# A change to a kernel

A Trainium2 kernel in Tile for eight cores. Each change is traced through the code before it is run; then its result is given, and at the end why.

## The inputs

From the reference program:

~~~python
kernel_name = 'mk_flamingo_gated_d1_seqx_r8_b3f39c'
~~~

The reference program's inputs, by name, type and shape, before any split over the cores:

~~~text
x: bfloat16 [16, 128, 256]
ctx_2048: bfloat16 [16, 128, 256]
g_xattn: bfloat16 [1]
g_ffn: bfloat16 [1]
L0_xattn_ssm_kernel: bfloat16 [16, 256]
L0_xattn_D: bfloat16 [16]
L0_ffn_w_router: bfloat16 [256, 32]
L0_ffn_corr_bias: bfloat16 [32]
L0_ffn_gate_w: bfloat16 [32, 256, 176]
L0_ffn_up_w: bfloat16 [32, 256, 176]
L0_ffn_down_w: bfloat16 [32, 176, 256]
L0_ffn_sh_gate_w: bfloat16 [256, 352]
L0_ffn_sh_up_w: bfloat16 [256, 352]
L0_ffn_sh_down_w: bfloat16 [352, 256]
~~~

## The kernel

This version passes the check below.

~~~python
import numpy as np
import concourse.bass as bass
from concourse import mybir
from concourse.kernels.custom_comms.operand import get_peer_info
from concourse.libnrt import PhysicalAddress, logical_to_physical_core_id
dt = mybir.dt
ALU = mybir.AluOpType
ACT = mybir.ActivationFunctionType
AX = mybir.AxisListType
ET = mybir.EngineType
F32, F32R, BF16, F16, I32 = dt.float32, dt.float32r, dt.bfloat16, dt.float16, dt.int32
E, M, H = 32, 176, 256
EPS = 1e-5
SKIP = 64
ALLC = ("core_a", "core_b", "hbm")
def input_shard_spec():
    return {
        "x": (None, ALLC, None),
        "ctx_2048": (None, ALLC, None),
        "L0_xattn_ssm_kernel": (ALLC, None),
        "L0_xattn_D": (ALLC,),
    }
def sub(ap, offset, dims):
    return bass.AP(ap.tensor, ap.offset + offset, [list(ap.ap[0])] + [list(d) for d in dims])
NSPEC, NSURE = 4, 3
def constants():
    import ml_dtypes
    eye = np.eye(128, dtype=np.float32)
    first = np.concatenate([eye, eye[:, ::-1]], axis=1)
    asc = np.broadcast_to(1 + np.arange(E, dtype=np.float32), (128, E))
    col = np.arange(128, dtype=np.float32)[:, None]
    second = np.concatenate([asc, col, 1 + col], axis=1)
    return first.astype(ml_dtypes.bfloat16), second.astype(ml_dtypes.bfloat16)
def kernel(tc, ins, outs):
    with tc.manual_schedule():
        emit(tc, ins, outs)
MORE = ((3,), (4,), (5,), (6,), (7,), (8, 9), (10, 11))
GROUPS = ((1, 2), (3, 4), (5, 6), (7,))
def emit(tc, ins, outs):
    nc = tc.nc
    x, ctx = ins["x"], ins["ctx_2048"]
    out = outs[0]
    c1_np, c2_np = constants()
    c1_d = nc.inline_tensor(c1_np, name="consts1")
    c2_d = nc.inline_tensor(c2_np, name="consts2")
    gats = [nc.dram_tensor(f"gathered{g[0]}", [16, 16 * len(g), 256], BF16) for g in GROUPS]
    with (
        tc.sbuf_pool(name="const", bufs=1) as cp,
        tc.sbuf_pool(name="wts", bufs=1) as wp,
        tc.sbuf_pool(name="work", bufs=1) as sp,
        tc.sbuf_pool(name="ring", bufs=4) as rp,
        tc.psum_pool(name="big", bufs=4) as pg,
        tc.psum_pool(name="small", bufs=2) as pt,
        tc.psum_pool(name="accs", bufs=1) as pa,
    ):
        kpad = cp.tile([2, 384], BF16, name="kpad")
        nc.vector.memset(kpad[:, 0:127], 0.0)
        nc.vector.memset(kpad[:, 383:384], 0.0)
        warm = cp.tile([128, 512], BF16, name="warm")
        nc.vector.memset(warm[:], 0.0)
        epsc = cp.tile([128, 1], F32, name="epsc")
        nc.vector.memset(epsc[:], EPS)
        c1 = cp.tile([128, 256], BF16, name="c1")
        c2 = cp.tile([128, E + 2], BF16, name="c2")
        xs = sp.tile([128, 2, 256], BF16, name="xs")
        xr = sp.tile([128, 2, 256], BF16, name="xr")
        cs = sp.tile([128, 2, 256], BF16, name="cs")
        nc.sync.dma_start(out=c1[:], in_=c1_d[:, :])
        nc.sync.dma_start(out=cs[:], in_=ctx.rearrange("b (g r) l -> (b g) r l", r=2))
        nc.sync.dma_start(out=kpad[:, 127:383], in_=ins["L0_xattn_ssm_kernel"][:, :])
        nc.sync.dma_start(out=xs[:], in_=x.rearrange("b (g r) l -> (b g) r l", r=2))
        gx = cp.tile([128, 1], BF16, name="gx")
        nc.gpsimd.dma_start(out=gx[:], in_=ins["g_xattn"][:].partition_broadcast(128))
        bias = cp.tile([128, E], BF16, name="bias")
        nc.gpsimd.dma_start(out=bias[:], in_=ins["L0_ffn_corr_bias"][:].partition_broadcast(128))
        dsk = cp.tile([128, 2], BF16, name="dsk")
        nc.gpsimd.dma_start(out=dsk[:], in_=ins["L0_xattn_D"][:].partition_broadcast(128))
        idb, flip = c1[:, 0:128], c1[:, 128:256]
        asc, col0, col1 = c2[:, 0:E], c2[:, E:E + 1], c2[:, E + 1:E + 2]
        hank = cp.tile([128, 2, 256], BF16, name="hank")
        toep = [[cp.tile([128, 128], F32R, name=f"toep{h}{o}") for o in range(2)] for h in range(2)]
        for h in range(2):
            src = kpad[h:h + 1, :]
            nc.sync.dma_start(out=hank[:, h], in_=bass.AP(src.tensor, src.offset, [list(src.ap[0]), [1, 128], [1, 256]]))
        nc.sync.dma_start(out=c2[:], in_=c2_d[:, :])
        wr = cp.tile([128, 2, E], BF16, name="wr")
        gf = cp.tile([128, 1], BF16, name="gf")
        nc.sync.dma_start(out=gf[:], in_=ins["g_ffn"][:].partition_broadcast(128))
        nc.sync.dma_start(out=wr[:], in_=ins["L0_ffn_w_router"].rearrange("(p k) e -> p k e", k=2))
        for h in range(2):
            nc.sync.dma_start(out=xr[:, h], in_=x[:, 8 * h:8 * h + 8, :])
        def warmup(n):
            for _ in range(n):
                w_ = pg.tile([128, 512], F32, name="gu")
                nc.tensor.matmul(w_[:], warm[:, 0:128], warm[:], start=True, stop=True)
        tg = cp.tile([128, 1], F32, name="tg")
        nc.scalar.preload_act_table_set("abs_reciprocal_sqrt_and_small")
        warmup(4)
        kt = [sp.tile([128, 256], BF16, name=f"kt{c}") for c in range(2)]
        qt = [sp.tile([128, 256], F32, name=f"qt{c}") for c in range(2)]
        ex = cp.tile([128, 3], F32, name="ex")
        base = cp.tile([128, 1], F32, name="base")
        onem = cp.tile([128, 128], BF16, name="onem")
        nc.vector.memset(onem[:], 1.0)
        comb = sp.tile([128, 2, 128], BF16, name="comb")
        nc.vector.memset(comb[:], 0.0)
        tgx = cp.tile([128, 1], F32, name="tgx")
        nc.gpsimd.memset(base[:], float(np.exp(2.0)))
        idh = cp.tile([128, 128], F16, name="idh")
        nc.gpsimd.tensor_copy(idh[:], idb)
        nc.gpsimd.tensor_scalar(ex[:, 0:1], gx[:], 30.0, None, ALU.min)
        nc.gpsimd.tensor_tensor(ex[:, 0:1], base[:], ex[:, 0:1], ALU.pow)
        bm = sp.tile([128, 8], BF16, name="bm")
        bi = sp.tile([128, 8], dt.uint32, name="bi")
        idf = cp.tile([128, 128], F32, name="idf")
        nc.vector.tensor_copy(idf[:], idb)
        nc.vector.max(bm[:], bias[:])
        nc.vector.max_index(bi[:], bm[:], bias[:])
        def transposed(dst, src, dtype, ident):
            tp = pt.tile([128, 2, 2, 128], dtype, name="tp")
            for c in range(2):
                for r in range(2):
                    nc.tensor.transpose(tp[:, c, r], src[:, r, 128 * c:128 * c + 128], ident)
            for c in range(2):
                nc.scalar.copy(dst[c][:].rearrange("s (p r) -> s r p", r=2), tp[:, c])
        transposed(kt, cs, BF16, idb)
        warmup(3)
        mv = sp.tile([128, 2, 2], F32, name="mv")
        for r in range(2):
            st = sp.tile([128, 6], F32, name=f"st{r}")
            nc.vector.bn_stats(st[:], xs[:, r])
            nc.vector.bn_aggr(mv[:, r], st[:])
        rs = sp.tile([128, 2], F32, name="rs")
        dI = [cp.tile([128, 128], BF16, name=f"dI{h}") for h in range(2)]
        dskf = cp.tile([128, 2], F32, name="dskf")
        nc.scalar.copy(dskf[:], dsk[:])
        for h in range(2):
            nc.scalar.activation(dI[h][:], idb, ACT.Copy, scale=dskf[:, h:h + 1])
        nc.scalar.activation(rs[:].unsqueeze(2), mv[:, :, 1:2], ACT.Abs_reciprocal_sqrt, bias=epsc[:])
        ns = 2 * NSPEC
        kvs = [[[sp.tile([128, 512], F32R, name=f"kv{h}{c}{n}") for n in range(2)] for c in range(2)] for h in range(2)]
        def head_cols(t, c, h):
            return t[c][:].rearrange("s (b h i) -> s b h i", h=2, i=8)[:, :, h]
        def make_kv(eng, h, c, n):
            k3 = head_cols(kt, c, h)
            eng.tensor_tensor(
                kvs[h][c][n][:].rearrange("p (i b j) -> p i b j", i=4, j=8),
                k3.rearrange("p b i -> p i b")[:, 4 * n:4 * n + 4].unsqueeze(3).broadcast_to([128, 4, 16, 8]),
                k3.unsqueeze(1).broadcast_to([128, 4, 16, 8]),
                ALU.mult,
            )
        make_kv(nc.vector, 0, 0, 0)
        for h, c, n in ((0, 1, 1), (0, 1, 0), (1, 0, 1), (1, 1, 1), (1, 1, 0)):
            make_kv(nc.gpsimd, h, c, n)
        q = sp.tile([128, 2, 256], F32, name="q")
        for r in range(2):
            nc.vector.tensor_scalar(q[:, r], xs[:, r], mv[:, r, 0:1], rs[:, r:r + 1], ALU.subtract, ALU.mult)
        nc.vector.tensor_scalar(ex[:, 1:2], ex[:, 0:1], 1.0, None, ALU.add)
        make_kv(nc.vector, 0, 0, 1)
        nc.vector.reciprocal(ex[:, 2:3], ex[:, 1:2])
        def flipped(h):
            tt = pt.tile([128, 256], F32, name="tp")
            nc.tensor.matmul(tt[:, 0:128], idb, dI[h][:], start=True, stop=False)
            nc.tensor.matmul(tt[:, 0:128], flip, hank[:, h, 0:128], start=False, stop=True)
            nc.tensor.matmul(tt[:, 128:256], flip, hank[:, h, 128:256], start=True, stop=True)
            return tt
        def finish_toep(h, tt):
            for o in range(2):
                nc.scalar.copy(toep[h][o][:], tt[:, 128 * o:128 * o + 128])
        ys, ps = {}, {}
        def conv(h, t, ns=(0, 1)):
            for n in ns:
                y = pg.tile([128, 512], F32, name="gu")
                for s in range(t + 1):
                    nc.tensor.matmul(y[:], toep[h][t - s][:], kvs[h][s][n][:], start=(s == 0), stop=(s == t))
                ys[h, t, n] = y
        def times_q(h, t, n, via_pool=False):
            if (h, t) not in ps:
                ps[h, t] = sp.tile([128, 1024], F32R, name=f"p{h}{t}")
            y, p = ys[h, t, n], ps[h, t]
            q3 = head_cols(qt, t, h).rearrange("p b i -> p i b")[:, 4 * n:4 * n + 4]
            eng = nc.vector
            if via_pool:
                yc = sp.tile([128, 512], F32, name=f"yc{h}{t}{n}")
                nc.scalar.copy(yc[:], y[:])
                y, eng = yc, nc.gpsimd
            eng.tensor_tensor(
                p[:, 512 * n:512 * n + 512].rearrange("p (i b j) -> p i b j", i=4, j=8),
                y[:].rearrange("p (i b j) -> p i b j", i=4, j=8),
                q3.unsqueeze(3).broadcast_to([128, 4, 16, 8]),
                ALU.mult,
            )
        x1p = [pa.tile([128, 256], F32, name=f"x1p{h}") for h in range(2)]
        def sum_heads(h, t, n):
            for i in range(4 * n, 4 * n + 4):
                nc.tensor.matmul(x1p[h][:, 128 * t:128 * t + 128], ps[h, t][:, 128 * i:128 * i + 128], idr[:], start=False, stop=((h, t, i) in ((0, 1, 7), (1, 0, 3))))
        def residual(h):
            nc.tensor.matmul(x1p[h][:], idb, xr[:, h], start=True, stop=False)
        finish_toep(0, flipped(0))
        conv(0, 0, (0,))
        make_kv(nc.vector, 1, 0, 0)
        nc.vector.scalar_tensor_tensor(tgx[:], ex[:, 0:1], -1.0, ex[:, 2:3], ALU.add, ALU.mult)
        qp = pt.tile([128, 2, 2, 128], F32, name="tp")
        for r in range(2):
            for c in range(2):
                nc.tensor.transpose(qp[:, c, r], q[:, r, 128 * c:128 * c + 128], idf[:])
        for c in range(2):
            nc.scalar.copy(qt[c][:].rearrange("s (p r) -> s r p", r=2), qp[:, c])
        tt1 = flipped(1)
        conv(0, 0, (1,))
        finish_toep(1, tt1)
        times_q(0, 0, 0)
        idr = cp.tile([128, 128], F32R, name="idr")
        nc.scalar.activation(idr[:], idb, ACT.Copy, scale=tgx[:])
        why = "slots past the last used pair hold an index out of bounds on purpose: their load is skipped"
        def registers(engine, ap):
            return nc.values_load_multi_w_load_instructions(ap, engines=(engine,), skip_runtime_bounds_check_because=why)[1]
        def load_pair(name, slots, pool_slots, pool_rows, late=None, pool_late=None):
            g_ = wp.tile([128, 2, 2, M], BF16, name=f"gw{name}")
            u_ = wp.tile([128, 2, 2, M], BF16, name=f"uw{name}")
            d_ = wp.tile([128, 3, H], BF16, name=f"dw{name}")
            down_rows = (((4, 0, 112, 0, slice(0, 112)), (3, 0, 64, 1, slice(112, 176))), ((2, 64, 128, 1, slice(0, 64)), (1, 0, 112, 2, slice(64, 176))))
            for s in range(2):
                def downs(eng, o, on_pool, s=s):
                    src = ins["L0_ffn_down_w"][bass.ds(o, 1)].rearrange("e m h -> (e m) h")
                    for need, lo, hi, b, rows in down_rows[s]:
                        if (pool_rows >= need) == on_pool:
                            eng.dma_start(out=d_[lo:hi, b], in_=src[rows], bounds_check="skip_entire_dma")
                def pool_downs(s=s, downs=downs):
                    downs(nc.gpsimd, pool_slots()[s], True)
                o = slots[s]
                for t_, nm_ in ((g_, "L0_ffn_gate_w"), (u_, "L0_ffn_up_w")):
                    src = ins[nm_][bass.ds(o, 1)].rearrange("e (p k) m -> (e p) (k m)", k=2)
                    nc.sync.dma_start(out=t_[:, s].rearrange("p k m -> p (k m)"), in_=src, bounds_check="skip_entire_dma")
                if late is None:
                    downs(nc.sync, o, False)
                else:
                    late.append(lambda o=o, downs=downs: downs(nc.sync, o, False))
                if pool_rows and pool_late is None:
                    pool_downs()
                elif pool_rows:
                    pool_late.append(pool_downs)
            return g_, u_, d_
        late = []
        def load_spec(lo, hi):
            for c in range(lo, hi):
                spec.append(load_pair(f"s{c}", spec_slots[2 * c:2 * c + 2], None, 0, late))
        spec = []
        spec_slots = registers(ET.SP, bi[0:1, 0:ns])
        load_spec(0, 1)
        shg = wp.tile([128, 2, 352], BF16, name="shg")
        shu = wp.tile([128, 2, 352], BF16, name="shu")
        shd = wp.tile([128, 3, H], BF16, name="shd")
        nc.sync.dma_start(out=shg[:], in_=ins["L0_ffn_sh_gate_w"].rearrange("(p k) m -> p k m", k=2))
        nc.sync.dma_start(out=shu[:], in_=ins["L0_ffn_sh_up_w"].rearrange("(p k) m -> p k m", k=2))
        load_spec(1, 2)
        for b, (o, w) in enumerate(((0, 112), (112, 128), (240, 112))):
            nc.sync.dma_start(out=shd[0:w, b], in_=ins["L0_ffn_sh_down_w"][o:o + w])
        load_spec(2, NSPEC)
        for downs in late:
            downs()
        conv(0, 1, (1, 0))
        residual(0)
        residual(1)
        times_q(0, 0, 1)
        times_q(0, 1, 1, via_pool=True)
        times_q(0, 1, 0)
        conv(1, 0, (0,))
        sum_heads(0, 0, 0)
        conv(1, 0, (1,))
        conv(1, 1, (1,))
        conv(1, 1, (0,))
        sum_heads(0, 0, 1)
        times_q(1, 0, 1, via_pool=True)
        times_q(1, 0, 0)
        times_q(1, 1, 1)
        times_q(1, 1, 0)
        sum_heads(0, 1, 0)
        sum_heads(0, 1, 1)
        def fold(eng, h, t):
            p = ps[h, t]
            eng.tensor_tensor(p[:, 0:512], p[:, 0:512], p[:, 512:1024], ALU.add)
        fold(nc.gpsimd, 1, 0)
        fold(nc.vector, 1, 1)
        xn = sp.tile([128, 2, 256], F16, name="xn")
        xnt = sp.tile([128, 2, 256], F16, name="xnt")
        rs2 = [sp.tile([128, 1], F32, name=f"rs2{h}") for h in range(2)]
        mv2 = [sp.tile([128, 2], F32, name=f"mv2{h}") for h in range(2)]
        def norm_stats(h):
            st = sp.tile([128, 6], F32, name=f"st2{h}")
            nc.vector.bn_stats(st[:], x1p[h][:])
            nc.vector.bn_aggr(mv2[h][:], st[:])
            nc.scalar.activation(rs2[h][:], mv2[h][:, 1:2], ACT.Abs_reciprocal_sqrt, bias=epsc[:])
        def norm_apply(h):
            nc.vector.tensor_scalar(xn[:, h], x1p[h][:], mv2[h][:, 0:1], rs2[h][:], ALU.subtract, ALU.mult)
        def norm_transpose(h):
            tp = pt.tile([128, 2, 128], F16, name="tp")
            for k in range(2):
                nc.tensor.transpose(tp[:, k], sub(xn[:], h * 256 + k, [[2, 128]]), idh[:])
            return tp
        lg = pt.tile([128, 2, E], F32, name="tp")
        def logits(h):
            for k in range(2):
                nc.tensor.matmul(lg[:, h], xnt[:, k, 128 * h:128 * h + 128], wr[:, k], start=(k == 0), stop=(k == 1))
        halves = [(w, lambda g, k, o=o, w=w: (shg, shu)[g][:, k, o:o + w]) for o, w in ((0, 112), (112, 128), (240, 112))]
        halves.append((112, lambda g, k: spec[0][g][:, 0, k, 0:112]))
        first_gu = []
        def gate_up_half(n, h):
            w, lhs = halves[n]
            if h == 0:
                first_gu.append(pg.tile([128, 512], F32, name="gu"))
            for f, g in ((128 * h, 0), (256 + 128 * h, 1)):
                for k in range(2):
                    nc.tensor.matmul(first_gu[n][0:w, f:f + 128], lhs(g, k), xnt[:, k, 128 * h:128 * h + 128], start=(k == 0), stop=(k == 1), skip_group_check=True)
        def middle(eng_copy, wts, pool, name):
            mids = []
            for g in range(2):
                m_ = pool.tile([128, 2, 2, 64], BF16, name=f"{name}{g}")
                eng_copy(m_[:], sub(wts[g][:], 112, [[176, 2], [240, 2], [1, 64]]))
                mids.append(m_)
            return mids
        smid = [middle(nc.scalar.copy, spec[0], sp, "smid0")]
        norm_stats(0)
        norm_apply(0)
        sum_heads(1, 1, 0)
        sum_heads(1, 0, 0)
        warmup(1)
        tp0 = norm_transpose(0)
        nc.scalar.copy(xnt[:, :, 0:128], tp0[:])
        norm_stats(1)
        warmup(2)
        logits(0)
        for n in range(3):
            gate_up_half(n, 0)
        nc.scalar.preload_act_table_set("silu_and_others")
        nc.scalar.activation(tg[:], gf[:], ACT.Tanh)
        norm_apply(1)
        tp1 = norm_transpose(1)
        nc.vector.tensor_copy(xnt[:, :, 128:256], tp1[:])
        gate_up_half(3, 0)
        logits(1)
        for n in range(4):
            gate_up_half(n, 1)
        bif = sp.tile([128, ns], F32, name="bif")
        nc.gpsimd.tensor_copy(bif[:], bi[:, 0:ns])
        colf = cp.tile([128, 2], F32, name="colf")
        nc.gpsimd.tensor_copy(colf[:], c2[:, E:E + 2])
        eqs = sp.tile([128, ns], F32, name="eqs")
        nc.gpsimd.tensor_scalar(eqs[:], bif[:], colf[:, 0:1], None, ALU.is_equal)
        seen = sp.tile([128, ns], F32, name="seen")
        nc.gpsimd.tensor_copy(seen[:, 0:1], eqs[:, 0:1])
        for s in range(1, ns):
            nc.gpsimd.tensor_tensor(seen[:, s:s + 1], seen[:, s - 1:s], eqs[:, s:s + 1], ALU.add)
        sels = sp.tile([128, ns], BF16, name="sels")
        nc.gpsimd.tensor_copy(sels[:, 0:1], eqs[:, 0:1])
        fresh = sp.tile([128, ns], F32, name="fresh")
        nc.gpsimd.tensor_scalar(fresh[:, 1:ns], seen[:, 0:ns - 1], 0.0, None, ALU.is_equal)
        nc.gpsimd.tensor_tensor(sels[:, 1:ns], eqs[:, 1:ns], fresh[:, 1:ns], ALU.mult)
        taken = cp.tile([128, E], BF16, name="taken")
        nc.gpsimd.tensor_scalar(taken[:], idb[:, 0:E], seen[:, ns - 1:ns], -256.0 * SKIP, ALU.mult, ALU.mult)
        htg = cp.tile([128, 1], F32, name="htg")
        nc.gpsimd.tensor_scalar(htg[:], tg[:], 0.5, None, ALU.mult)
        smid += [middle(nc.gpsimd.tensor_copy, spec[c], sp, f"smid{c}") for c in range(1, NSPEC - 1)]
        gaps = [g[:, :, :] for g in gats]
        with tc.collective(replica_groups=[list(range(8))], shared_outs=gaps, sems=len(GROUPS)) as cc:
            th = sp.tile([128, 2, E], F32, name="th")
            nc.scalar.activation(th[:], lg[:], ACT.Tanh, scale=0.5)
            sc = sp.tile([128, 2, E], F32, name="sc")
            nc.gpsimd.tensor_scalar(sc[:], th[:], htg[:, 0:1], htg[:, 0:1], ALU.mult, ALU.add)
            def gate_up(w, lhs):
                gu = pg.tile([128, 512], F32, name="gu")
                for f, g in ((0, 0), (256, 1)):
                    for k in range(2):
                        nc.tensor.matmul(gu[0:w, f:f + 256], lhs(g, k), xnt[:, k], start=(k == 0), stop=(k == 1))
                return gu
            def silu(gu, w, name=None):
                sil = sp.tile([128, 256], BF16, name=name) if name else rp.tile([128, 256], BF16, name="sil")
                nc.scalar.activation(sil[0:w], gu[0:w, 0:256], ACT.Silu)
                return sil
            def gated(gu, w, pool, name, sil=None):
                sil = silu(gu, w) if sil is None else sil
                a = pool.tile([128, 256], BF16, name=name)
                nc.vector.tensor_tensor(a[0:w], gu[0:w, 256:512], sil[0:w], ALU.mult)
                between(1)
                return a
            def gated_off_vector(gu, w, name, scale=None):
                sil = rp.tile([128, 256], BF16, name="sil")
                nc.scalar.activation(sil[0:w], gu[0:w, 0:256], ACT.Silu)
                up = rp.tile([128, 256], BF16, name="up")
                if scale is None:
                    nc.scalar.copy(up[0:w], gu[0:w, 256:512])
                else:
                    nc.scalar.activation(up[0:w], gu[0:w, 256:512], ACT.Copy, scale=scale[0:w])
                a = sp.tile([128, 256], BF16, name=name)
                nc.gpsimd.tensor_tensor(a[0:w], up[0:w], sil[0:w], ALU.mult)
                return a
            def down_mm(a, w, rows, last=False):
                for h in range(2):
                    nc.tensor.matmul(x1p[h][:], a[0:w, 128 * h:128 * h + 128], rows, start=False, stop=last, skip_group_check=True)
            def flush(queue, keep):
                while len(queue) > keep:
                    down_mm(*queue.pop(0))
            def pair_blocks(wts, mid):
                g_, u_, d_ = wts
                raw = (g_, u_)
                return (
                    (112, lambda g, k: raw[g][:, 0, k, 0:112], ((0, 112, 0),), d_[0:112, 0]),
                    (112, lambda g, k: raw[g][:, 1, k, 64:176], ((0, 112, 1),), d_[0:112, 2]),
                    (128, lambda g, k: mid[g][:, k].rearrange("p s m -> p (s m)"), ((0, 64, 0), (64, 128, 1)), d_[:, 1]),
                )
            def combine_rows(selectors):
                cbp = pt.tile([128, 2, 256], F32, name="tp")
                for s in range(2):
                    nc.tensor.matmul(cbp[:, s], selectors[s].broadcast_to([128, 128]), combT[:], start=True, stop=True)
                cbs = rp.tile([128, 2, 256], BF16, name="cbs")
                nc.scalar.copy(cbs[:], cbp[:])
                return cbs
            def weigh(a, mults, cbs, a2):
                for lo, hi, s in mults:
                    nc.vector.tensor_tensor(a2[lo:hi], a[lo:hi], cbs[lo:hi, s], ALU.mult)
                between(1)
                return a2
            pending, early = [], []
            for b, (o, w) in enumerate(((0, 112), (112, 128), (240, 112))):
                a = gated_off_vector(first_gu[b], w, f"sha{b}", tg[:])
                pending.append((a, w, shd[0:w, b]))
            blocks = [pair_blocks(spec[c], smid[c]) for c in range(2)]
            w, lhs, mults, rows = blocks[0][0]
            early.append((gated_off_vector(first_gu[3], w, "ea0"), w, mults, rows))
            early_gu = [gate_up(*blocks[0][b][0:2]) for b in (1, 2)]
            early_sil = [silu(early_gu[b - 1], blocks[0][b][0], f"sila{b}") for b in (1, 2)]
            sfc = sp.tile([128, 2, E], F32, name="sfc")
            nc.vector.scalar_tensor_tensor(sfc[:], bias[:].unsqueeze(1).broadcast_to([128, 2, E]), 2.0, th[:], ALU.mult, ALU.add)
            s4 = sfc[:].rearrange("p h (g f) -> p (h g) f", f=4)
            pr = sp.tile([128, 16, 6], F32, name="pr")
            nc.vector.tensor_tensor(pr[:, :, 0:3], s4[:, :, 0:3], s4[:, :, 1:4], ALU.add)
            nc.vector.tensor_tensor(pr[:, :, 3:5], s4[:, :, 0:2], s4[:, :, 2:4], ALU.add)
            nc.vector.tensor_tensor(pr[:, :, 5:6], s4[:, :, 0:1], s4[:, :, 3:4], ALU.add)
            gs = sp.tile([128, 16], F32, name="gs")
            nc.vector.tensor_reduce(gs[:], pr[:], AX.X, ALU.max)
            m8 = sp.tile([128, 2, 8], F32, name="m8")
            for h in range(2):
                nc.vector.max(m8[:, h], gs[:, 8 * h:8 * h + 8])
            low = sp.tile([128, 16], F32, name="low")
            nc.vector.tensor_tensor(low[:].rearrange("p (h g) -> p h g", h=2), gs[:].rearrange("p (h g) -> p h g", h=2), m8[:, :, 3:4].broadcast_to([128, 2, 8]), ALU.is_lt)
            mk = sp.tile([128, 2, E], F32, name="mk")
            nc.vector.scalar_tensor_tensor(mk[:].rearrange("p h (g f) -> p (h g) f", f=4), low[:].unsqueeze(2).broadcast_to([128, 16, 4]), -1e30, s4, ALU.mult, ALU.add)
            m6 = sp.tile([128, 2, 8], F32, name="m6")
            for h in range(2):
                nc.vector.max(m6[:, h], mk[:, h])
            use = sp.tile([128, 2, E], BF16, name="use")
            nc.vector.tensor_tensor(use[:], mk[:], m6[:, :, 5:6].broadcast_to([128, 2, E]), ALU.is_ge)
            nc.vector.tensor_tensor(comb[:, :, 0:E], use[:], sc[:], ALU.mult)
            combT = sp.tile([128, 256], BF16, name="combT")
            key = sp.tile([128, 4, E], F32, name="key")
            val = sp.tile([128, E], F32, name="val")
            sel = sp.tile([128, E], BF16, name="sel")
            offs = sp.tile([1, E], I32, name="offs")
            miss = sp.tile([1, E], F32, name="miss")
            num = sp.tile([1, 1], F32, name="num")
            isact = sp.tile([1, E], F32, name="isact")
            numi = sp.tile([1, 1], I32, name="numi")
            routed_w = []
            def load_range(lo, hi, later=None):
                slots = registers(ET.SP, offs[0:1, 2 * lo:2 * hi])
                on_pool = []
                def pool_slots(c):
                    if not on_pool:
                        on_pool.extend(registers(ET.Pool, offs[0:1, 2 * lo:2 * hi]))
                    return on_pool[2 * (c - lo):2 * (c - lo) + 2]
                for c in range(lo, hi):
                    routed_w.append(load_pair(c, slots[2 * (c - lo):2 * (c - lo) + 2], lambda c=c: pool_slots(c), 4 - c % 2, pool_late=later))
            def slots_of(lo, hi):
                p = nc.gpsimd
                n = (hi - lo) // 2
                v2 = val[0:1, lo:hi].rearrange("p (c s) -> p s c", s=2)
                m = miss[:, lo // 2:hi // 2]
                o2 = offs[:, lo:hi].rearrange("p (c s) -> p s c", s=2)
                sure = min(n, max(0, NSURE - lo // 2))
                if sure:
                    p.tensor_scalar(m[:, 0:sure], v2[:, 0, 0:sure], 0.0, None, ALU.is_equal)
                if sure < n:
                    p.tensor_scalar(m[:, sure:n], v2[:, 0, sure:n], 0.0, float(SKIP), ALU.is_equal, ALU.mult)
                less = sp.tile([1, 2, n], F32, name=f"less{lo}")
                p.tensor_scalar(less[:], v2, -1.0, 0.0, ALU.add, ALU.max)
                p.tensor_tensor(less[:], less[:], m.unsqueeze(1).broadcast_to([1, 2, n]), ALU.add)
                p.tensor_copy(o2, less[:])
            pool_loads = []
            def pool_part():
                for f in pool_loads:
                    f()
            def later_rounds():
                v = nc.vector
                yield lambda: (v.scalar_tensor_tensor(key[:, 0], oc[:], 0.0, asc, ALU.is_gt, ALU.mult), nc.gpsimd.tensor_scalar(isact[:], key[0:1, 0], 0.0, None, ALU.is_gt))
                yield lambda: (v.max(val[:, 0:8], key[:, 0]), slots_of(0, 8), load_range(0, 4, pool_loads))
                yield lambda: (v.tensor_reduce(num[:], isact[:], AX.X, ALU.add), nc.gpsimd.tensor_copy(numi[:], num[:]))
                yield lambda: v.match_replace(key[:, 1], val[:, 0:8], key[:, 0], 0.0)
                yield lambda: v.max(val[:, 8:16], key[:, 1])
                yield lambda: v.match_replace(key[:, 2], val[:, 8:16], key[:, 1], 0.0)
                yield lambda: (v.max(val[:, 16:24], key[:, 2]), slots_of(8, 24), load_range(4, 6, pool_loads),
                               nc.gpsimd.tensor_scalar(sel[:, 0:24], val[:, 0:24], colf[:, 1:2], None, ALU.is_equal), pool_part(), load_rare())
            def load_rare():
                n = nc.values_load(numi[0:1, 0:1], engines=(ET.SP, ET.Pool), min_val=0, max_val=E, skip_runtime_bounds_check_because="a count of experts")
                with tc.If(n > 12, preferred_fallthrough_block=False):
                    load_range(6, 8)
                    with tc.If(n > 16, preferred_fallthrough_block=False):
                        load_range(8, 12)
            todo = iter(())
            def between(n):
                for _ in range(n):
                    op = next(todo, None)
                    if op is not None:
                        op()
            def next_gate(b):
                wb, lhs, mb, rb = blocks[1][b]
                gu = gate_up(wb, lhs)
                return gu, silu(gu, wb, f"silc{b}")
            def weigh_early(b):
                a, w, mults, rows = early[b]
                return weigh(a, mults, cba, sp.tile([128, 256], BF16, name=f"eb{b}")), w, rows
            def gate_next(b, gu, sil):
                wb, lhs, mb, rb = blocks[1][b]
                return gated(gu, wb, sp, f"ec{b}", sil), wb, mb, rb
            gs0 = next_gate(0)
            flush(pending, 2)
            tpc = pt.tile([128, 2, 128], BF16, name="tp")
            for h in range(2):
                nc.tensor.transpose(tpc[:, h], comb[:, h], idb)
            nc.vector.tensor_copy(combT[:].rearrange("p (h t) -> p h t", h=2), tpc[:])
            gs1 = next_gate(1)
            for b in (1, 2):
                w, lhs, mults, rows = blocks[0][b]
                early.append((gated(early_gu[b - 1], w, sp, f"ea{b}", early_sil[b - 1]), w, mults, rows))
            cba = combine_rows([sels[:, s:s + 1] for s in range(2)])
            flush(pending, 1)
            after = [gate_next(0, *gs0)]
            gs2 = next_gate(2)
            pending.append(weigh_early(0))
            cbb = combine_rows([sels[:, 2 + s:3 + s] for s in range(2)])
            flush(pending, 1)
            after.append(gate_next(1, *gs1))
            pending.append(weigh_early(1))
            oc = pt.tile([128, E], F32, name="tp")
            nc.tensor.matmul(oc[:], onem[:], taken[:], start=True, stop=False)
            for h in range(2):
                nc.tensor.matmul(oc[:], onem[:], use[:, h], start=False, stop=(h == 1))
            todo = later_rounds()
            first = gate_up(*pair_blocks(spec[2], smid[2])[0][0:2])
            first = first, silu(first, 112)
            after.append(gate_next(2, *gs2))
            pending.append(weigh_early(2))
            flush(pending, 2)
            def hint(n):
                if n < len(MORE):
                    tc.mark_branch_hint_location(f"more{n}", hint="LikelyTaken", engines=(ET.PE, ET.Activation, ET.DVE))
            for b, (a, w, mults, rows) in enumerate(after):
                a2 = weigh(a, mults, cbb, sp.tile([128, 256], BF16, name=f"ed{b}"))
                if b == 0:
                    cbs = combine_rows([sels[:, 4 + s:5 + s] for s in range(2)])
                flush(pending, 2)
                pending.append((a2, w, rows))
            def slot(c):
                return [sel[:, 2 * c + s:2 * c + 1 + s] for s in range(2)]
            def run_pair(name, wts, mid, queue, cbs, following, keep_tiles=False, first=None):
                if first is None:
                    first = gate_up(*pair_blocks(wts, mid)[0][0:2])
                    first = first, silu(first, 112)
                gu0, sil0 = first
                mid = mid or middle(nc.scalar.copy, wts, rp, "mid")
                blks = pair_blocks(wts, mid)
                nxt = None
                for b, (w, lhs, mults, rows) in enumerate(blks):
                    a = gated(gu0, w, rp, "a", sil0) if b == 0 else gated(gate_up(w, lhs), w, rp, "a")
                    a2 = weigh(a, mults, cbs, sp.tile([128, 256], BF16, name=f"a2_{name}_{b}") if keep_tiles else rp.tile([128, 256], BF16, name="a2"))
                    flush(queue, 2)
                    queue.append((a2, w, rows))
                    if b == 1 and following:
                        nxt = combine_rows(following)
                return nxt
            def routed(c, queue, cbs, more, keep_tiles=False):
                return run_pair(c, routed_w[c], None, queue, cbs, slot(c + 1) if more else None, keep_tiles)
            for c in range(2, NSPEC):
                if c == NSPEC - 1:
                    between(99)
                cbs = run_pair(f"s{c}", spec[c], smid[c] if c < NSPEC - 1 else None, pending, cbs, [sels[:, 2 * c + 2 + s:2 * c + 3 + s] for s in range(2)] if c + 1 < NSPEC else slot(0), first=first if c == 2 else None)
            nexp = nc.values_load(numi[0:1, 0:1], engines=(ET.PE, ET.Activation, ET.DVE), min_val=0, max_val=E, skip_runtime_bounds_check_because="a count of experts")
            fin = [sp.tile([128, 256], BF16, name=f"fin{h}") for h in range(2)]
            for c in range(NSURE):
                if c == NSURE - 2:
                    hint(0)
                cbs = routed(c, pending, cbs, c + 1 < NSURE, c == NSURE - 1)
            between(99)
            def end(queue):
                flush(queue, 0)
                nc.scalar.copy(fin[0][:], x1p[0][:])
                nc.vector.tensor_copy(fin[1][:], x1p[1][:])
            def rest(n, queue):
                if n == len(MORE):
                    end(queue)
                    return
                with tc.If(nexp > 2 * MORE[n][0], preferred_fallthrough_block=False, label=f"more{n}") as cmp:
                    hint(n + 1)
                    mine = list(queue)
                    c0 = MORE[n][0]
                    cb = combine_rows([sel[:, 2 * c0 + s:2 * c0 + 1 + s] for s in range(2)])
                    for c in MORE[n]:
                        cb = routed(c, mine, cb, c != MORE[n][-1], True)
                    rest(n + 1, mine)
                with cmp.Else():
                    end(list(queue))
            rest(0, pending)
            for arm in tc.SwitchCoreId([ET.Pool, ET.SP, ET.Activation], n=128):
                chip = arm.logical - arm.logical % 8
                def peer(r):
                    return PhysicalAddress.from_phys(logical_to_physical_core_id(chip + r))
                def mask(r):
                    return get_peer_info(peer(r), peer(0)).peer_dma_mask
                r = arm.logical % 8
                if r:
                    to = peer(0)
                    n = [r in g for g in GROUPS].index(True)
                    for h in range(2):
                        row = 16 * (r - GROUPS[n][0]) + 8 * h
                        cc.remote_dma(gaps[n][:, row:row + 8, :], fin[h][:], remote_sem=cc.sems[n], pid=to.pnc, routing_id=to.rid, dma_engine_mask=mask(r))
                else:
                    nc.scalar.dma_start(out=out[:, 0:8, :], in_=fin[0][:])
                    nc.sync.dma_start(out=out[:, 8:16, :], in_=fin[1][:])
                    cc.wait_entry_barrier(synchronizes=[])
                    for n, g in enumerate(GROUPS):
                        cc.wait_inc(cc.sems[n], sum(2 * mask(k).bit_count() for k in g), acquire=[gaps[n]])
                        (nc.scalar if n % 2 else nc.sync).dma_start(out=out[:, 16 * g[0]:16 * g[-1] + 16, :], in_=gaps[n])
~~~

## The check

Each version is built for the chip and then run in the instruction-level simulator with its race detector on. The run must end, and the outputs must be finite and agree with the reference within bounds. A version can fail by a data race, a semaphore race, a deadlock, NaN or inf, wrong values, a read of memory that it has not written, or a refusal by the build. The simulator fills memory that was never written with NaN and refuses most reads of bytes that still belong to an earlier tile. Tile gives a tile its slot at its first write; tiles of one tag take their slots in the order in which the code first writes them, while other ready work may be reordered; a deadlock over slots is found when the kernel is built. The race detector takes semaphore waits and drains, with what follows from them, as order. Queue order serves between TensorE's matmuls and transposes, except in the row-tile case below; on another engine it does not order a compute instruction's write after an earlier compute instruction's read, whatever the distance. It also counts as data races, when nothing orders them, two engines on one PSUM bank and 32-partition quadrant, reads included; two matmuls from different row tiles of one tiling mode into one bank and quadrant; and two Pool instructions in which different Q7 cores both read or both write the same 16 partitions, the cores being counted from each operand's start partition. A wait on an engine's compute instruction covers its earlier compute instructions. Most reads of SBUF or PSUM bytes last written under another tensor's name are refused, padding included.

## Change 1, to the kernel above

~~~diff
--- before.py
+++ after.py
@@ -492,18 +492,38 @@
             def later_rounds():
                 v = nc.vector
                 yield lambda: (v.scalar_tensor_tensor(key[:, 0], oc[:], 0.0, asc, ALU.is_gt, ALU.mult), nc.gpsimd.tensor_scalar(isact[:], key[0:1, 0], 0.0, None, ALU.is_gt))
-                yield lambda: (v.max(val[:, 0:8], key[:, 0]), slots_of(0, 8), load_range(0, 4, pool_loads))
+                yield lambda: (v.max(val[:, 0:8], key[:, 0]), slots_of(0, 8), load_range(0, 1, pool_loads))
                 yield lambda: (v.tensor_reduce(num[:], isact[:], AX.X, ALU.add), nc.gpsimd.tensor_copy(numi[:], num[:]))
                 yield lambda: v.match_replace(key[:, 1], val[:, 0:8], key[:, 0], 0.0)
                 yield lambda: v.max(val[:, 8:16], key[:, 1])
                 yield lambda: v.match_replace(key[:, 2], val[:, 8:16], key[:, 1], 0.0)
-                yield lambda: (v.max(val[:, 16:24], key[:, 2]), slots_of(8, 24), load_range(4, 6, pool_loads),
-                               nc.gpsimd.tensor_scalar(sel[:, 0:24], val[:, 0:24], colf[:, 1:2], None, ALU.is_equal), pool_part(), load_rare())
+                yield lambda: (v.max(val[:, 16:24], key[:, 2]), nc.gpsimd.tensor_scalar(sel[:, 0:24], val[:, 0:24], colf[:, 1:2], None, ALU.is_equal), slots_of(8, 24))
+            rowsb = sp.tile([24, 256], BF16, name="rowsb")
+            cbd = {}
+            def send_rows(lo, hi):
+                t_ = wp.tile([128, 2 * (hi - lo), 256], BF16, name=f"cb{lo}")
+                src = rowsb[2 * lo:2 * hi, :]
+                pitch = list(src.ap[0])
+                nc.sync.dma_start(out=t_[:].rearrange("p s t -> s p t"), in_=bass.AP(src.tensor, src.offset, [pitch, [0, 128], [1, 256]]))
+                for c in range(lo, hi):
+                    cbd[c] = t_[:, 2 * (c - lo):2 * (c - lo) + 2]
+            def later_loads():
+                rows = pt.tile([24, 256], F32, name="tp")
+                nc.tensor.matmul(rows[:], sel[:, 0:24], combT[:], start=True, stop=True)
+                nc.scalar.copy(rowsb[:], rows[:])
+                send_rows(1, 3)
+                load_range(1, 4, pool_loads)
+                send_rows(3, 6)
+                load_range(4, 6, pool_loads)
+                pool_part()
+                load_rare()
             def load_rare():
                 n = nc.values_load(numi[0:1, 0:1], engines=(ET.SP, ET.Pool), min_val=0, max_val=E, skip_runtime_bounds_check_because="a count of experts")
                 with tc.If(n > 12, preferred_fallthrough_block=False):
+                    send_rows(6, 8)
                     load_range(6, 8)
                     with tc.If(n > 16, preferred_fallthrough_block=False):
+                        send_rows(8, 12)
                         load_range(8, 12)
             todo = iter(())
             def between(n):
@@ -561,7 +581,7 @@
                 pending.append((a2, w, rows))
             def slot(c):
                 return [sel[:, 2 * c + s:2 * c + 1 + s] for s in range(2)]
-            def run_pair(name, wts, mid, queue, cbs, following, keep_tiles=False, first=None):
+            def run_pair(name, wts, mid, queue, cbs, following, keep_tiles=False, first=None, hook=None):
                 if first is None:
                     first = gate_up(*pair_blocks(wts, mid)[0][0:2])
                     first = first, silu(first, 112)
@@ -574,21 +594,23 @@
                     a2 = weigh(a, mults, cbs, sp.tile([128, 256], BF16, name=f"a2_{name}_{b}") if keep_tiles else rp.tile([128, 256], BF16, name="a2"))
                     flush(queue, 2)
                     queue.append((a2, w, rows))
+                    if b == 0 and hook:
+                        hook()
                     if b == 1 and following:
                         nxt = combine_rows(following)
                 return nxt
-            def routed(c, queue, cbs, more, keep_tiles=False):
-                return run_pair(c, routed_w[c], None, queue, cbs, slot(c + 1) if more else None, keep_tiles)
+            def routed(c, queue, cbs, keep_tiles=False):
+                run_pair(c, routed_w[c], None, queue, cbs, None, keep_tiles)
             for c in range(2, NSPEC):
                 if c == NSPEC - 1:
                     between(99)
-                cbs = run_pair(f"s{c}", spec[c], smid[c] if c < NSPEC - 1 else None, pending, cbs, [sels[:, 2 * c + 2 + s:2 * c + 3 + s] for s in range(2)] if c + 1 < NSPEC else slot(0), first=first if c == 2 else None)
+                cbs = run_pair(f"s{c}", spec[c], smid[c] if c < NSPEC - 1 else None, pending, cbs, [sels[:, 2 * c + 2 + s:2 * c + 3 + s] for s in range(2)] if c + 1 < NSPEC else slot(0), first=first if c == 2 else None, hook=later_loads if c == NSPEC - 1 else None)
             nexp = nc.values_load(numi[0:1, 0:1], engines=(ET.PE, ET.Activation, ET.DVE), min_val=0, max_val=E, skip_runtime_bounds_check_because="a count of experts")
             fin = [sp.tile([128, 256], BF16, name=f"fin{h}") for h in range(2)]
             for c in range(NSURE):
                 if c == NSURE - 2:
                     hint(0)
-                cbs = routed(c, pending, cbs, c + 1 < NSURE, c == NSURE - 1)
+                routed(c, pending, cbd[c] if c else cbs, c == NSURE - 1)
             between(99)
             def end(queue):
                 flush(queue, 0)
@@ -601,10 +623,8 @@
                 with tc.If(nexp > 2 * MORE[n][0], preferred_fallthrough_block=False, label=f"more{n}") as cmp:
                     hint(n + 1)
                     mine = list(queue)
-                    c0 = MORE[n][0]
-                    cb = combine_rows([sel[:, 2 * c0 + s:2 * c0 + 1 + s] for s in range(2)])
                     for c in MORE[n]:
-                        cb = routed(c, mine, cb, c != MORE[n][-1], True)
+                        routed(c, mine, cbd[c], True)
                     rest(n + 1, mine)
                 with cmp.Else():
                     end(list(queue))
~~~

### Trace

1. Hunks in order.
 - `later_rounds`: the second step now calls `load_range(0, 1, pool_loads)`. The last step keeps `v.max`, then `sel`, then `slots_of(8, 24)`, and drops the loads.
 - New SBUF: `rowsb` [24,256] BF16; tiles `cb1` (4 rows), `cb3` (6), `cb6` (4), `cb8` (8), each row 256 BF16.
 - New `send_rows`: an SP DMA from SBUF to SBUF.
 - New `later_loads`: one matmul into tag "tp", a ScalarE copy, sends and loads. `load_rare` gains two sends.
 - `run_pair` gains `hook`, called after block 0. `routed` loses `following`, and its callers take `cbd[c]`.
 - `rest` loses its `combine_rows`.

2. The rows matmul. `sel[:, 0:24]` is the stationary operand, K=128, M=24; `combT` is moving, N=256. The output [24,256] F32 is 1 KiB per partition, inside one bank. Row j is the sum over e of `sel[e, j] * combT[e, t]`. The old `combine_rows` took the same sum for selector column j and repeated it on 128 partitions, so the mathematics carries over. Both operands are BF16.

3. Is `sel` written before this read? `between(99)` at `c == NSPEC - 1` drains `todo` before `run_pair("s3", ...)`, and the hook fires inside that call. The last lambda writes `sel[:, 0:24]` from `val[:, 0:24]`, whose three parts come from the three `v.max` calls. `combT` is written earlier by `nc.vector.tensor_copy`. All 24 rows and 256 columns are therefore defined, and the tracked tiles supply the waits.

4. PSUM slots. "big" takes 4 banks, "small" 2, "accs" 2, which makes 8. The new "tp" tile has one reader, `nc.scalar.copy(rowsb[:], rows[:])`, issued directly after. The next "tp" is `combine_rows(slot(0))` in block 1, whose own reader follows too. No tile is held across a later one here: `oc` was last read by the first round. No slot cycle forms.

5. Registers and offsets. `load_range(0, 1)` reads `offs[0:1, 0:2]` after `slots_of(0, 8)`. `load_range(1, 4)` reads 2:8, `(4, 6)` reads 8:12, after `slots_of(8, 24)` was called; `(6, 8)` reads 12:16 and `(8, 12)` reads 16:24. `routed_w` is appended in order 0, 1..3, 4..5, 6..7, 8..11, so the index equals the pair. `pool_slots` for the first range is still called only from `pool_part()`, with its own `lo=0, hi=1`. Pair 1 gives `slots[2*(1-1):2]`, the right two registers.

6. Consumers. c=0 uses `cbs`, returned by the s3 run through `slot(0)`. c=1,2 use `cbd` from `send_rows(1, 3)`; 3..5 from `send_rows(3, 6)`; 6,7 and 8..11 from the rare sends. In `rest`, pairs 6 and 7 each have their own test (`nexp > 12`, `> 14`), while the SP guard is `n > 12`; pairs 8.. need `> 16`, guarded alike. Those reads are covered exactly as their weights are. `cbd[c]` is `t_[:, 2*(c-lo):2*(c-lo)+2]`, shape [128,2,256], which matches `cbs[lo:hi, s]`.

7. Source pattern of `send_rows(1, 3)`: `src = rowsb[2:6, :]`, pitch [256, 4], then [0,128], [1,256]. Dim 0 steps one partition row, the repeat is a step of 0 in a source, and the last dim is contiguous. A source may repeat. This side is legal.

8. Destination pattern: `t_[:].rearrange("p s t -> s p t")`. `t_` is [128, 4, 256], so its row is 1024 elements and the AP is [[1024,128],[256,4],[1,256]]. After the rearrangement it is [[256,4],[1024,128],[1,256]]. The leading dim now steps 256 elements inside a partition, and dim 1 steps a whole partition 128 times. Can an SBUF-side DMA operand say this? The Trainium skill, page "DMA: Bandwidth & Descriptors", states that the DGE takes the partition from dim 0 only and applies later steps inside that partition's row. It adds that neuron-cc refuses the plain transposed form with NCC_IBIR661/662. This operand is a plain transposition of the first two dims of a whole tile, with no split partition dim. The exemption for destinations walked through a shape register does not fit, since all counts here are constants.

9. Could an existing line normalise it? The printed `dma_start` takes the AP as given. The other SBUF destinations, such as `hank[:, h]`, `d_[lo:hi, b]` and `t_[:, s].rearrange("p k m -> p (k m)")`, keep the partition first. The `hank` source walks inside one partition, which is a different case. Whether the builder reorders matching dims of both sides is not visible; swapping both would put the source's partition in dim 1 and leave the same fault there.

10. Were it to lower as written, the chip would place later steps of 1024 elements along a partition, beyond the 2 KiB row of `cb1`: 128 steps of 2 KiB reach 256 KiB, past the 224 KiB partition. Partitions of `cb1` that `weigh` reads would stay unwritten. No reading under that rule gives right values.

11. Remaining places. `send_rows(3, 6)` has row 1536 and AP [[256,6],[1536,128],[1,256]], and the two rare sends have the same form. Descriptor counts are small (4×128 rows of 512 B). Added SBUF is 512 + 2048 + 3072 + 2048 + 4096 = 11776 bytes per partition, against tiles that stay well below the limit. The SP `If` reads only `rowsb`, written before it.

12. Weighing. Dataflow, slots, indices and order hold. The one fault is the transposed SBUF destination in every `send_rows`, which is static, so it should be met while the kernel is built. If the build let it through, the next outcomes would be an unwritten or out-of-bounds access, or a pass if the tools treat the pattern as flat addresses. The forecast is a refusal by the build.

Verdict before the run: the build refuses it (chance of passing: 27 in 100).

### Result

The version was refused by the build.

~~~text
ValueError: I-755: neuron-cc cannot compile the DMA traced at kernel.py:602. Its destination access pattern on cb1_754 is [[256, 4], [1024, 128], [1, 256]] ([step, count] in elements, after Bass reshaped it to match the other side), starting at element 0. Dim 0 has a step of 256, but dim 0 on SB visits partitions, which are 1024 elements apart in this tensor. To stay inside one partition, make that partition dim 0 with a count of 1 and put the steps in later dims, for example tile[p : p + 1, :].rearrange("o (a b) -> o a b", b=...). To visit several partitions, step a multiple of 1024 elements, or issue one DMA for each step of dim 0.
~~~

## Trying a fix

Step 8 found it: the destination [[256, 4], [1024, 128], [1, 256]] on cb1 at kernel.py:602 leads with a slot step. One DMA per row keeps 128 partitions first and walks one rowsb partition, as hank does; all four send_rows calls are mended.

~~~diff
--- before.py
+++ after.py
@@ -503,7 +503,7 @@
             def send_rows(lo, hi):
                 t_ = wp.tile([128, 2 * (hi - lo), 256], BF16, name=f"cb{lo}")
-                src = rowsb[2 * lo:2 * hi, :]
-                pitch = list(src.ap[0])
-                nc.sync.dma_start(out=t_[:].rearrange("p s t -> s p t"), in_=bass.AP(src.tensor, src.offset, [pitch, [0, 128], [1, 256]]))
+                for s in range(2 * (hi - lo)):
+                    src = rowsb[2 * lo + s:2 * lo + s + 1, :]
+                    nc.sync.dma_start(out=t_[:, s], in_=bass.AP(src.tensor, src.offset, [list(src.ap[0]), [0, 128], [1, 256]]))
                 for c in range(lo, hi):
                     cbd[c] = t_[:, 2 * (c - lo):2 * (c - lo) + 2]
~~~

Each destination becomes [[row, 128], [1, 256]] and each source [[256, 1], [0, 128], [1, 256]], so neither side steps partitions in a later dim. The sends grow from 4 DMAs to 22, of which 12 are in the rare arms; space is unchanged. The risks are the step of 0 in an SBUF source and a second fault behind the refusal, such as one in the conditional sends. A pass is the likelier outcome. Chance of passing: 77 in 100.

The patched version passed the check.

The pass confirms one DMA per row with `out=t_[:, s]`, and bears out that an SBUF source with a step of 0 in a later dim is accepted; the patched version was not run on a chip. The patch cures the fault, and its lines write no wait. It gives up one DMA per `send_rows` call, so the code has 22 sends on `nc.sync` for 4, 12 of them issued only where a rare arm is taken. All four calls share the mended line, so no other place remains. The hunks were not tested one by one.

## Why change 1 failed

The rule is that dim 0 of an SBUF operand visits partitions. It comes from the build's own check, and the Trainium skill's page "DMA: Bandwidth & Descriptors" has the chip's side of it. Before the change no DMA carried these rows: `combine_rows` broadcast the selector in the stationary operand, so the matmul produced each row on all 128 partitions and `nc.scalar.copy(cbs[:], cbp[:])` kept them there.

On a chip. The build refuses this version, so no program exists and nothing reaches a chip.

The trace in hindsight. The forecast was right, and step 8 decided it. The result settles step 9's doubt: the builder does reshape a side to match the other, but the list it prints here is still the one of step 8, with no dims reordered, and the pattern is refused. Its sentence "The printed `dma_start` takes the AP as given" therefore says too much.

Step 11 is false in "The SP `If` reads only `rowsb`, written before it": `load_rare` also loads `numi` for its condition, and `load_range(6, 8)` and `load_range(8, 12)` read `offs` and the weights. Step 1 is false in "`routed` loses `following`": `routed` loses its parameter `more`, while `following` stays a parameter of `run_pair` and is passed as `None`. Its word "keeps" also hides a reordering: before the change `slots_of(8, 24)` came before `sel`, and now it comes after. None of these slips touches the refusal, and the patched version passes with the new order.

Step 10 rests on a lowering that the build refused, so no run tested it.

To carry over. When a change adds a DMA with a rearranged SBUF operand, write out its [step, count] list and check that dim 0 steps whole partitions, unless its count is 1, and that the later dims stay inside a partition's row. A copy of several SBUF rows to all partitions can be split into one DMA per row, with a source of one partition that repeats in a later dim and a destination that keeps its partition first.
